# A change to a kernel

A Trainium2 kernel in raw Bass. Each change is traced through the code before it is run; then its result is given, and at the end why.

## The inputs

From the reference program:

~~~python
kernel_name = 'mk_vit_tower_postln_d1_tok_img768_r4_ded6db'
~~~

The reference program's inputs, by name, type and shape:

~~~text
x: float32 [64, 3, 224, 224]
L0_tok_Wp: float32 [192, 768]
L0_tok_bp: float32 [192]
L0_attn_bias: float32 []
L0_attn_Wq: float32 [192, 192]
L0_attn_bq: float32 [192]
L0_attn_Wk: float32 [192, 192]
L0_attn_bk: float32 [192]
L0_attn_Wv: float32 [192, 192]
L0_attn_bv: float32 [192]
L0_attn_Wo: float32 [192, 192]
L0_attn_bo: float32 [192]
L0_ffn_slots: float32 [64, 192]
L0_ffn_scale: float32 [64]
L0_ffn_fc1_weight: float32 [64, 192, 768]
L0_ffn_fc1_bias: float32 [64, 768]
L0_ffn_fc2_weight: float32 [64, 768, 192]
L0_ffn_fc2_bias: float32 [64, 192]
L0_ffn_norm_weight: float32 [192]
~~~

## The kernel

This version passes the check below. Parts that the changes do not touch are left out, as marked.

~~~python
from contextlib import ExitStack
from collections import namedtuple
import concourse.bass as bass
from concourse import mybir
F32 = mybir.dt.float32
BF16 = mybir.dt.bfloat16
ALU = mybir.AluOpType
ACT = mybir.ActivationFunctionType
AX_X = mybir.AxisListType.X
NB, NTOK, D = 64, 196, 192
PATCH = 768
HEADS, HD = 12, 16
NS, F = 64, 768
TT = 2
TP = NTOK // TT
KT = 2
KP = D // KT
# ... lines 18 to 23 left out
PARTS = 3
# ... lines 25 to 28 left out
SBUF_WORDS = 53200
NPAIR = NS // 2
At = namedtuple("At", "n half par")
def nxt(b):
    return At(b.n + 1, b.half + b.par % 2, (b.par + 1) % 2)
def prv(b):
    return At(b.n - 1, b.half - 1 + b.par % 2, (b.par + 1) % 2)
def at(n):
    return At(n, n // 2, n % 2)
def later(b, n):
# ... lines 39 to 46 stand in the diff
LOWEST = -3.4028234e38
Ringed = namedtuple("Ringed", "n half par turn ring")
def ringed(i, u):
    return Ringed(RING * i + u, 2 * i + u // 2, u % 2, i + u // RING, u % RING)
class Step:
    def __init__(self, i, u):
        self.i, self.u = i, u
    def has(self, lag):
        return not isinstance(self.i, int) or 0 <= RING * self.i + self.u - lag < NPAIR
    def back(self, lag):
        return ringed(self.i, self.u - lag)
def route(engine, step):
    for n in range(-1, 2 * RING):
        step(Step(n // RING, n % RING))
    with engine.Fori(2, NPAIR // RING - 1) as i:
        for u in range(RING):
            step(Step(i, u))
    for u in range(RING + 4):
        step(Step(NPAIR // RING - 1, u))
class Layout:
    def __init__(self, arena, start):
        self.arena, self.at = arena, start
    def take(self, parts, *dims):
# ... lines 70 to 72 left out
        ap = self.arena[0:parts, self.at:self.at + size]
# ... lines 74 to 80 left out
    def take_bf16(self, parts, *dims):
# ... lines 82 to 86 left out
        return self.take(parts, size // 2).bitcast(BF16).rearrange(
            f"p ({' '.join(names)}) -> p {' '.join(names)}", **kw)
def vit_tower(nc, x, wp, bp, attn_bias, wqk, bqk, wv, bv, wo, bo, slots, scale, w1, w2, b2,
              norm_w, norm_c, ident_d, out):
    qk_dram = nc.dram_tensor("qk_parts", (2, MT, PARTS, 128, NTOK), BF16, kind="Internal").ap()
    lc_dram = nc.dram_tensor("logit_coefficients", (NB, NTOK), F32, kind="Internal").ap()
    y2_dram = nc.dram_tensor("slot_outputs", (NPAIR, 2, NB, D), F32, kind="Internal").ap()
    with ExitStack() as ctx:
        def sem(name):
            return ctx.enter_context(nc.semaphore(name))
        arena = ctx.enter_context(nc.sbuf_tensor("arena", [128, SBUF_WORDS], F32))
# ... lines 98 to 104 left out
        bp_c = keep.take(128, 2)
        nw_c = keep.take(KP, KT)
        bqk_c = keep.take(128, MT)
        slwT = keep.take(KP, KT, NS)
# ... lines 109 to 117 left out
        y_words, c_words, w_words = KT * NB * NS, NPAIR * NTOK, 2 * KT * F + 2 * FK * D
        big_at = SBUF_WORDS - (y_words + c_words + 2 * w_words)
        big = Layout(arena, big_at)
        comb = big.take(128, NPAIR, NTOK)
        yT = big.take(KP, KT, NB, NS)
        w_at = big.at
        w1_s, w2_s = [], []
        for _ in range(2):
            w1_s.append(big.take(KP + 1, 2, 2, KT, F // 2))
            w2_s.append(big.take(128, 2, FK, D))
        assert tab.at <= big_at
        p1 = Layout(arena, big_at)
        xs = [p1.take(128, PK, NTOK) for _ in range(2)]
        wp_s = p1.take(128, PK, D)
        wqk_s = p1.take(KP, KT, MT * 128)
        wv_s = p1.take(KP, KT, D)
        wo_s = p1.take(128, 2, D)
        hT = [p1.take(KP, KT, NTOK) for _ in range(2)]
        parts = [p1.take_bf16(128, n, PARTS, NTOK) for n in (2, 1)]
        rest = [p1.take(128, n, NTOK) for n in (2, 1)]
        stacks = [[p1.take_bf16(STACK, HEADS, NTOK) for _ in range(2)] for _ in range(2)]
        vz = [p1.take(TP, TT, PAIRS * 4, HD) for _ in range(2)]
        sig = p1.take(TP, PAIRS, 2, TT, NTOK)
        aT = p1.take(128, 2, NTOK)
# ... lines 142 to 152 left out
        hT2 = [p2.take(KP, 2, KT, NTOK) for _ in range(2)]
        lcb = [p2.take(128, NTOK) for _ in range(2)]
        zs = [p2.take(128, NTOK) for _ in range(2)]
        pt = [p2.take(128, NTOK) for _ in range(2)]
# ... lines 157 to 164 left out
        yst = [p3.take(KP + 1, KT, 2, NB) for _ in range(2)]
# ... lines 166 to 170 left out
        cst = [p4.take(128, NTOK) for _ in range(RING)]
# ... lines 172 to 178 left out
        ps_av, ps_x, ps_y, ps_z = bank(4), bank(5), bank(6), bank(7)
        def tiles(b, p, n):
            return b[0:p, 0:2 * n].rearrange("p (t n) -> p t n", t=2)
        const_in = sem("const_in")
        x_in = [sem("x_in0"), sem("x_in1")]
        (tok_done, hT_ready, qk01_done, qk2_done, qk01_high, qk2_high, qk01_rest, qk2_rest, qk01_mid, qk2_mid, qk01_parts,
         qk2_parts, v_done, v_ready, tr_done,
         hb_ready, sc_done, sig_done, av_done, aT_ready, o_done, r_ready, st_ready, mv_ready, u_ready,
         ss_ready, kept) = (sem(n) for n in (
             "tok_done", "hT_ready", "qk01_done", "qk2_done", "qk01_high", "qk2_high", "qk01_rest", "qk2_rest", "qk01_mid",
# ... lines 189 to 195 stand in the diff
            "tables_dve", "tables_act", "slT_done", "slwT_ready"))
        lcT_done, lcT_ready, lc_out = sem("lcT_done"), sem("lcT_ready"), sem("lc_out")
        lc_in = [sem("lc_in0"), sem("lc_in1")]
        h1_ready = [sem("h1_ready0"), sem("h1_ready1")]
        (h1_kept, hT2_done, hT2_ready, lg_done, zs_ready, nmt_ready, zr_done, mx_ready, zm_ready,
         ez_ready, sm_ready, rc_ready, en_ready, pt_ready, rzt_ready, pn_ready, d_done, dr_ready, e_done,
         comb_ready, y_done, ys_ready, yT_done, yT_ready) = (sem(n) for n in (
             "h1_kept", "hT2_done", "hT2_ready", "lg_done", "zs_ready", "nmt_ready", "zr_done",
             "mx_ready", "zm_ready", "ez_ready", "sm_ready", "rc_ready", "en_ready", "pt_ready",
             "rzt_ready", "pn_ready", "d_done", "dr_ready", "e_done", "comb_ready", "y_done", "ys_ready",
             "yT_done", "yT_ready"))
        w1_in = [[sem(f"w1_in{q}_{half}") for half in range(2)] for q in range(2)]
        w2_in = [[sem(f"w2_in{q}_{half}") for half in range(2)] for q in range(2)]
        b2_in, y2_biased = sem("b2_in"), sem("y2_biased")
        (yst_ready, ones_set, fc1_half, fc1_done, hid_ready, hidT_done, hidT_ready, fc2_half, fc2_done,
         y2_ready) = (sem(n) for n in (
             "yst_ready", "ones_set", "fc1_half", "fc1_done", "hid_ready", "hidT_done", "hidT_ready",
             "fc2_half", "fc2_done", "y2_ready"))
        y2_out = [sem("y2_out0"), sem("y2_out1")]
        y2_in = [sem(f"y2_in{u}") for u in range(RING)]
        (cst_ready, cm_done, rf_ready, st4_ready, mv4_ready, sd4_ready, rs4_ready, nm4_ready, ob_ready) = (
            sem(n) for n in ("cst_ready", "cm_done", "rf_ready", "st4_ready", "mv4_ready", "sd4_ready",
                             "rs4_ready", "nm4_ready", "ob_ready"))
        out_done = [sem(f"out_done{u}") for u in range(RING)]
        consts = [
            (wp_s, wp), (bp_c, bp), (wqk_s, wqk), (bqk_c, bqk),
# ... lines 222 to 225 left out
        for tile, row in ((bv_b, bv), (bo_b, bo), (nw_b, norm_w)):
            for t in range(TT):
                consts.append((tile[:, t, :], row.rearrange("(a d) -> a d", a=1).to_broadcast([TP, D])))
        CONSTS = 16 * len(consts)
# ... lines 230 to 232 left out
        def _(sp):
# ... lines 234 to 237 left out
            def restack(b, fresh=False):
                for w, made in ((0, qk01_parts), (1, qk2_parts)):
                    if w == 0 and not fresh:
                        sp.wait_ge(stack_in[b.par], 16 * 2 * len(Q_STACK) * b.half)
                    sp.wait_ge(made, b.n + 1)
                    sp.dma_start(qk_dram[b.par, (0, 2)[w]:(2, MT)[w]].rearrange("m c p n -> p (m c) n"),
                                 parts[w].rearrange("p m c n -> p (m c) n")).then_inc(parts_out[w], 16)
                if not fresh:
# ... lines 246 to 248 left out
                for w, order in ((0, Q_STACK), (1, K_STACK)):
                    src = qk_dram[b.par].rearrange("m c (w f h) n -> c w f m (h n)", w=2, f=HD)
                    for i, part in enumerate(order):
                        sp.dma_start(stacks[w][b.par][HD * i:HD * (i + 1)].rearrange("p (m h) n -> p m (h n)", m=MT),
                                     src[part, w]).then_inc(stack_in[b.par], 16)
            for n in range(2):
                sp.dma_start(xs[n], x[n]).then_inc(x_in[n], 16)
                for tile, src in (consts[0:4] if n == 0 else consts[4:]):
                    sp.dma_start(tile, src).then_inc(const_in, 16)
            def step(b, more=True, fresh=False):
                if more:
                    load_x(nxt(nxt(b)))
                restack(b, fresh)
            step(at(0), fresh=True)
            step(at(1), fresh=True)
            with sp.Fori(1, NB // 2 - 1) as i:
                step(At(2 * i, i, 0))
                step(At(2 * i + 1, i, 1))
            step(at(NB - 2), more=False)
            step(at(NB - 1), more=False)
            def load_w1(j):
                for half, used in enumerate((fc1_half, fc1_done)):
                    if later(j, 2):
                        sp.wait_ge(used, j.n - 1)
                    sp.dma_start(w1_s[j.par][:, half].rearrange("p s k f -> p s (k f)"),
                                 w1[bass.ds(2 * j.n, 2), half].rearrange("s p k f -> p s (k f)")
                                 ).then_inc(w1_in[j.par][half], 16)
            def load_w2(j):
                for half, used in enumerate((fc2_half, fc2_done)):
                    if later(j, 2):
                        sp.wait_ge(used, j.n - 1)
                    ks = slice(half * (FK // 2), (half + 1) * (FK // 2))
                    sp.dma_start(w2_s[j.par][:, :, ks, :].rearrange("p s k d -> p s (k d)"),
                                 w2[bass.ds(2 * j.n, 2), :, ks, :].rearrange("s p k d -> p s (k d)")
                                 ).then_inc(w2_in[j.par][half], 16)
# ... lines 284 to 287 left out
            def load_lc(p):
                if later(p, 2):
                    sp.wait_ge(zs_ready, p.n - 1)
                for u in range(2):
                    sp.dma_start(lcb[p.par][NS * u:NS * u + NS, :],
                                 lc_dram[bass.ds(2 * p.n + u, 1), :].to_broadcast([NS, NTOK])
# ... lines 294 to 301 left out
            with sp.Fori(1, NPAIR // 2) as i:
                load_lc(At(2 * i, i, 0))
                load_lc(At(2 * i + 1, i, 1))
# ... lines 305 to 311 left out
            def step(j, w1_too=True):
                ahead = nxt(nxt(j))
                if w1_too:
                    load_w1(nxt(ahead))
                load_w2(ahead)
                store_y2(j)
            with sp.Fori(0, NPAIR // 2 - 2) as i:
                step(At(2 * i, i, 0))
                step(At(2 * i + 1, i, 1))
            step(at(NPAIR - 4))
            step(at(NPAIR - 3), w1_too=False)
# ... lines 323 to 328 left out
            def load_y2(i):
                if later(i, RING):
# ... lines 331 to 337 left out
            with sp.Fori(1, NPAIR // RING) as i:
# ... lines 339 to 342 left out
        @block.tensor
        def _(pe):
            mm, tr = nc.tensor.matmul, nc.tensor.transpose
            def tok(b, part):
                if part == 0:
                    if b.par == 0:
                        for landed in x_in:
                            pe.wait_ge(landed, 16 * (b.half + 1))
                    if later(b, 2):
# ... lines 352 to 357 stand in the diff
                            mm(ps_x[64 * u:64 * u + 64, NTOK:2 * NTOK], wp_s[:, k, 128:D], xs[u][:, k, :],
                               start=k == 0, stop=k == PK - 1)
                ks = range(PK) if b.par == 0 else range(part * (PK // 2), (part + 1) * (PK // 2))
                if b.par == 1 or part == 1:
                    for k in ks:
                        last = mm(ps_x[:, 0:NTOK], wp_s[:, k, 0:128], xs[b.par][:, k, :],
                                  start=k == 0, stop=k == PK - 1)
                if part == 1:
                    last.then_inc(tok_done, 1)
            def qk_tiles(b, tiles_in, bankap, done):
                for i, m in enumerate(tiles_in):
                    for k in range(KT):
                        last = mm(bankap[:, i * NTOK:(i + 1) * NTOK], wqk_s[:, k, m * 128:(m + 1) * 128],
                                  hT[b.par][:, k, :], start=k == 0, stop=k == KT - 1)
                last.then_inc(done, 1)
            def qk01(b):
                pe.wait_ge(hT_ready, b.n + 1)
                if later(b, 3):
                    pe.wait_ge(r_ready, b.n - 2)
                elif b.n == 1:
                    pe.wait_ge(qk01_rest, 1)
                qk_tiles(b, (0, 1), ps_y, qk01_done)
            def qk2(b):
                if later(b, 2):
                    pe.wait_ge(hb_ready, b.n)
                elif b.n == 1:
                    pe.wait_ge(qk2_rest, 1)
                qk_tiles(b, (2,), ps_z, qk2_done)
            def by_token(lhs, w, bankap, done):
                o = tiles(bankap, TP, D)
                for t in range(TT):
                    for k in range(KT):
                        last = mm(o[:, t, :], lhs[:, k, t * TP:(t + 1) * TP], w[:, k, :],
                                  start=k == 0, stop=k == KT - 1)
# ... lines 392 to 397 stand in the diff
            def h_transposed1(b):
                pe.wait_ge(qk2_rest, max(b.n + 1, 2) if isinstance(b.n, int) else b.n + 1)
                if not later(b, 2) and b.n == 1:
                    pe.wait_ge(hb_ready, 1)
                o = tiles(ps_z, TP, D)
                for t in range(TT):
                    for k in range(KT):
                        last = tr(o[:, t, k * KP:(k + 1) * KP], hT[b.par][:, k, t * TP:(t + 1) * TP],
                                  ident[0:KP, 0:KP])
                last.then_inc(tr_done, 1)
            def scores(b, g, first=False):
                if g == 0:
                    pe.wait_ge(stack_in[b.par], 16 * 2 * len(Q_STACK) * (b.half + 1))
                if not (first and g < 2):
                    pe.wait_ge(sig_done, 6 * b.n + g - 1)
                q_st, k_st = stacks[0][b.par], stacks[1][b.par]
                for a in range(2):
                    h = 2 * g + a
                    for t in range(TT):
                        last = mm(ps_sc[g % 2][0:TP, a, t * NTOK:(t + 1) * NTOK],
                                  k_st[:, h, t * TP:(t + 1) * TP], q_st[:, h, :],
                                  start=True, stop=True)
                last.then_inc(sc_done, 1)
            def attend(b, half, first=False):
                pe.wait_ge(sig_done, 6 * b.n + (4, 6)[half])
                if half == 0:
                    pe.wait_ge(v_ready, b.n + 1)
                    if not first:
                        pe.wait_ge(aT_ready, b.n)
                def strip(c, g, a, t, start, stop):
                    vt = vz[b.par][:, t, 4 * g + 2 * a:4 * g + 2 * a + 2, :]
                    return mm(ps_av[32 * c:32 * c + 32, half * NTOK:(half + 1) * NTOK],
                              vt.rearrange("p a f -> p (a f)"), sig[:, g, a, t, :], start=start, stop=stop)
                if half == 0:
                    for a in range(2):
                        for t in range(TT):
                            for c in range(STRIPS):
                                last = strip(c, c, a, t, a == 0 and t == 0, a == 1 and t == TT - 1)
                else:
                    for t in range(TT):
                        for c in range(STRIPS):
                            last = strip(c, STRIPS + c // 2, c % 2, t, t == 0, t == TT - 1)
                last.then_inc(av_done, 1)
            def o_proj(b):
                pe.wait_ge(aT_ready, b.n + 1)
                pe.wait_ge(qk01_rest, min(b.n + 3, NB) if isinstance(b.n, int) else b.n + 3)
                by_token(aT, wo_s, ps_y, o_done)
            def step(b, first=False, project_next=True, value_next=True):
                ahead = nxt(nxt(b))
                scores(b, 0, first)
                if not first:
                    attend(prv(b), 1)
                if value_next:
                    values(nxt(b))
                scores(b, 1, first)
                if value_next:
                    h_transposed1(nxt(b))
                if project_next:
                    tok(ahead, 0)
                scores(b, 2)
                if project_next:
                    tok(ahead, 1)
                scores(b, 3)
                if not first:
                    o_proj(prv(b))
                scores(b, 4)
                attend(b, 0, first)
                if project_next:
                    qk01(ahead)
                scores(b, 5)
                if project_next:
                    qk2(ahead)
            pe.wait_ge(const_in, CONSTS)
            for n in range(2):
                for part in range(2):
                    tok(at(n), part)
                qk01(at(n))
                qk2(at(n))
            values(at(0))
            h_transposed1(at(0))
            step(at(0), first=True)
            with pe.Fori(0, NB // 2 - 2) as i:
                step(At(2 * i + 1, i, 1))
                step(At(2 * i + 2, i + 1, 0))
            step(at(NB - 3))
            step(at(NB - 2), project_next=False)
            step(at(NB - 1), project_next=False, value_next=False)
            attend(at(NB - 1), 1)
            o_proj(at(NB - 1))
            pe.wait_ge(r_ready, NB)
# ... lines 488 to 491 left out
            for k in range(KT):
                last = tr(ps_y[0:KP, k * NS:(k + 1) * NS], slot_sq[:, k * KP:(k + 1) * KP], ident[0:NS, 0:NS])
            last.then_inc(slT_done, 1)
            pe.wait_ge(slwT_ready, 1)
            def h_transposed(p):
                for s in h1_ready:
                    pe.wait_ge(s, p.n + 1)
                if later(p, 1):
                    pe.wait_ge(hT2_ready, p.n)
                for u in range(2):
                    o = tiles(bank(u), KP, NTOK)
                    for k in range(KT):
                        for t in range(TT):
                            last = tr(o[:, k, t * TP:(t + 1) * TP], h1s[p.ring][:, u, t, k * KP:(k + 1) * KP],
                                      ident[0:TP, 0:TP])
                last.then_inc(hT2_done, 1)
            def logits(p):
                pe.wait_ge(hT2_ready, p.n + 1)
                if later(p, 1):
                    pe.wait_ge(zs_ready, p.n)
                for k in range(KT):
                    for u in range(2):
                        last = mm(bank(2)[NS * u:NS * u + NS, 0:NTOK], slwT[:, k, :], hT2[p.par][:, u, k, :],
                                  start=k == 0, stop=k == KT - 1)
                last.then_inc(lg_done, 1)
            def logit_rows(p):
                pe.wait_ge(zs_ready, p.n + 1)
                if later(p, 1):
# ... lines 520 to 523 left out
            def weights_transposed(p):
                pe.wait_ge(pn_ready, p.n + 1)
                if later(p, 1):
# ... lines 527 to 531 left out
                if later(p, 1):
# ... lines 533 to 536 left out
            def slot_inputs(p):
                pe.wait_ge(dr_ready, p.n + 1)
                if later(p, 1):
# ... lines 540 to 545 left out
            def y_transposed(p):
                pe.wait_ge(ys_ready, p.n + 1)
                if later(p, 1):
                    pe.wait_ge(yT_ready, p.n)
                for k in range(KT):
                    last = tr(bank(7)[0:KP, 2 * NS * k:2 * NS * (k + 1)], ys[p.par][:, k * KP:(k + 1) * KP], ident)
# ... lines 552 to 561 left out
            def fc1(j, fresh=False):
                pe.wait_ge(yst_ready, j.n + 1)
                if not fresh:
                    pe.wait_ge(hid_ready, j.n - 1)
                for half in range(2):
                    pe.wait_ge(w1_in[j.par][half], 16 * (j.half + 1))
                    for k in range(KT):
                        K = KP + 1 if k == KT - 1 else KP
                        for s in range(2):
                            last = mm(bank(2 * j.par + half)[64 * s:64 * s + 64, 0:F // 2],
                                      yst[j.par][0:K, k, s, :],
                                      w1_s[j.par][0:K, half, s, k, :],
                                      start=k == 0, stop=k == KT - 1)
                    last.then_inc((fc1_half, fc1_done)[half], 1)
            def hidden_transposed(j):
                pe.wait_ge(hid_ready, j.n + 1)
                if later(j, 1):
# ... lines 579 to 582 left out
            def fc2(j):
                pe.wait_ge(hidT_ready, j.n + 1)
                if later(j, 1):
                    pe.wait_ge(y2_ready, j.n)
                for half in range(2):
                    pe.wait_ge(w2_in[j.par][half], 16 * (j.half + 1))
                    for k in range(half * (FK // 2), (half + 1) * (FK // 2)):
# ... lines 590 to 592 left out
                    last.then_inc((fc2_half, fc2_done)[half], 1)
            def expert(j, last=False, fresh=False):
                hidden_transposed(j)
                if not last:
                    fc1(nxt(j), fresh)
                fc2(j)
            fc1(at(0), fresh=True)
            expert(at(0), fresh=True)
            with pe.Fori(0, NPAIR // 2 - 1) as i:
                expert(At(2 * i + 1, i, 1))
                expert(At(2 * i + 2, i + 1, 0))
            expert(at(NPAIR - 1), last=True)
            def combine(i):
                pe.wait_ge(y2_biased, i.n + 1)
                pe.wait_ge(cst_ready, i.n + 1)
                if later(i, RING):
# ... lines 609 to 619 left out
            with pe.Fori(1, NPAIR // RING) as i:
                for u in range(RING):
                    combine(ringed(i, u))
        @block.scalar
        def _(act):
            fn = nc.scalar.activation
            def sigmoid(b, g, first=False):
                act.wait_ge(sc_done, 6 * b.n + g + 1)
                if not first:
                    act.wait_ge(av_done, 2 * b.n + g // STRIPS - 1)
                fn(sig[:, g].rearrange("p a t n -> p a (t n)"), ps_sc[g % 2][0:TP, :, 0:TT * NTOK],
                   ACT.Sigmoid, bias=abias, scale=float(D) ** -0.5).then_inc(sig_done, 1)
            def h_out(b):
# ... lines 633 to 645 stand in the diff
                    act.wait_ge(parts_out[w], 16 * b.n)
                for i in range((2, 1)[w]):
                    m = 2 * w + i
                    last = fn(parts[w][:, i, 0, :], (ps_y, ps_z)[w][:, i * NTOK:(i + 1) * NTOK],
                              ACT.Identity, bias=bqk_c[:, m:m + 1])
                last.then_inc((qk01_high, qk2_high)[w], 1)
            def step(b, first=False, project_next=True):
                ahead = nxt(nxt(b))
                for g in range(3):
                    sigmoid(b, g, first)
# ... lines 656 to 661 stand in the diff
                sigmoid(b, 5, first)
                if project_next:
                    high_part(ahead, 1)
# ... lines 665 to 670 stand in the diff
            with act.Fori(0, NB // 2 - 2) as i:
                step(At(2 * i + 1, i, 1))
                step(At(2 * i + 2, i + 1, 0))
            step(at(NB - 3))
            step(at(NB - 2), project_next=False)
            step(at(NB - 1), project_next=False)
            act.wait_ge(tables_dve, 1)
            fn(lcoef, tmp, ACT.Sqrt).then_inc(tables_act, 1)
            act.wait_ge(tables_dve, 2)
            fn(slot_s[:, 1:2], slot_s[:, 0:1], ACT.Sqrt).then_inc(tables_act, 1)
            act.wait_ge(tables_dve, 7)
            fn(lcoef, tmp, ACT.Sqrt).then_inc(tables_act, 1)
            fn(ssu, ssu, ACT.Sqrt).then_inc(tables_act, 1)
            def normalise(p):
                if later(p, 4):
                    act.wait_ge(y_done, p.n - 3)
                    act.wait_ge(h1_kept, p.n - 3)
                for t in range(TT):
                    row = bass.ds(4 * p.n + t, 1)
                    last = fn(h1s[p.ring][:, 0, t, :], res[:, row, :].rearrange("p a d -> p (a d)"),
                              ACT.Identity, bias=nmr[:, row], scale=rstd[:, row])
                last.then_inc(h1_ready[0], 1)
            def hT2_out(p):
                act.wait_ge(hT2_done, p.n + 1)
                if later(p, 2):
                    act.wait_ge(lg_done, p.n - 1)
                fn(hT2[p.par].rearrange("p u k n -> p u (k n)"),
                   bank(0, 2).rearrange("p (u n) -> p u n", u=2)[0:KP, :, 0:KT * NTOK],
                   ACT.Identity).then_inc(hT2_ready, 1)
            def exp_slots(p):
                act.wait_ge(zm_ready, p.n + 1)
                fn(ez[p.par], ez[p.par], ACT.Exp).then_inc(ez_ready, 1)
            def exp_tokens(p):
                act.wait_ge(nmt_ready, p.n + 1)
                if later(p, 2):
                    act.wait_ge(d_done, p.n - 1)
                fn(pt[p.par], zs[p.par], ACT.Exp, bias=nmt[p.par], accum_out=zt[p.par]).then_inc(pt_ready, 1)
            def comb_out(p):
                act.wait_ge(e_done, p.n + 1)
                fn(comb[:, bass.ds(p.n, 1), :].rearrange("p a n -> p (a n)"),
                   bank(5)[:, 0:NTOK], ACT.Copy).then_inc(comb_ready, 1)
            def y_out(p):
                act.wait_ge(y_done, p.n + 1)
                if later(p, 2):
                    act.wait_ge(yT_done, p.n - 1)
                fn(ys[p.par], bank(6)[:, 0:D], ACT.Copy).then_inc(ys_ready, 1)
            def yT_out(p):
                act.wait_ge(yT_done, p.n + 1)
                for k in range(KT):
                    last = fn(yT[:, k, bass.ds(2 * p.n, 2), :].rearrange("p u s -> p (u s)"),
                              bank(7)[0:KP, 2 * NS * k:2 * NS * (k + 1)], ACT.Copy, scale=nw_c[:, k:k + 1])
# ... lines 722 to 729 left out
            def gelu(j):
                act.wait_ge(fc1_done, j.n + 1)
                if later(j, 1):
                    act.wait_ge(hidT_done, j.n)
                fn(hid.rearrange("p (h f) -> p h f", h=2),
# ... lines 735 to 737 left out
            with act.Fori(0, NPAIR // 2 - 1) as i:
                gelu(At(2 * i + 1, i, 1))
                gelu(At(2 * i + 2, i + 1, 0))
            gelu(at(NPAIR - 1))
            def root(i):
                act.wait_ge(mv4_ready, i.n + 1)
                fn(sd4[i.ring], mv4[i.ring][:, :, 1], ACT.Sqrt, bias=eps_c).then_inc(sd4_ready, 1)
            def final(i):
                act.wait_ge(nm4_ready, i.n + 1)
                if later(i, RING):
                    act.wait_ge(out_done[i.ring], 16 * i.turn)
                for t in range(4):
                    last = fn(ob[i.ring][:, t, :], rf[i.ring][:, t, :], ACT.Identity,
                              bias=nm4[i.ring][:, t:t + 1], scale=rs4[i.ring][:, t:t + 1])
# ... lines 752 to 758 left out
            with act.Fori(1, NPAIR // RING - 1) as i:
# ... lines 760 to 767 left out
        def _(pool):
            copy = nc.gpsimd.tensor_copy
            nc.gpsimd.memset(eps_c, EPS)
            for v in vz:
                last = nc.gpsimd.memset(v, 0.0)
            last.then_inc(vz_zero, 1)
            def keep_rows(b):
                pool.wait_ge(r_ready, b.n + 1)
                copy(res[:, bass.ds(2 * b.n, 2), :], rt[b.par]).then_inc(kept, 1)
                pool.wait_ge(mv_ready, b.n + 1)
# ... lines 778 to 802 stand in the diff
                        pool.wait_ge(s, RING * i + u + 1)
                    copy(res[:, bass.ds(2 * TT * (RING * i + u), 2 * TT), :],
                         h1s[u].rearrange("p u t d -> p (u t) d")).then_inc(h1_kept, 1)
            pool.wait_ge(yT_ready, NPAIR)
            pool.wait_ge(comb_ready, NPAIR)
            pool.wait_ge(h1_kept, NPAIR)
            for n, y in enumerate(yst):
                nc.gpsimd.memset(y[KP:KP + 1], 1.0).then_inc(ones_set, 1)
                pool.wait_ge(ones_set, n + 1)
            def stage_y(j, fresh=False):
                if not fresh:
                    pool.wait_ge(fc1_done, j.n - 1)
                for k in range(KT):
                    last = copy(yst[j.par][0:KP, k], yT[:, k, :, bass.ds(2 * j.n, 2)].rearrange("p b s -> p s b"))
# ... lines 817 to 819 left out
            with pool.Fori(1, NPAIR // 2) as i:
                stage_y(At(2 * i, i, 0))
                stage_y(At(2 * i + 1, i, 1))
            def stage_c(i):
                if later(i, RING):
                    pool.wait_ge(cm_done, i.n - RING + 1)
                copy(cst[i.ring], comb[:, bass.ds(i.n, 1), :].rearrange("p a n -> p (a n)")).then_inc(cst_ready, 1)
# ... lines 827 to 833 left out
            with pool.Fori(1, NPAIR // RING) as i:
# ... lines 835 to 837 left out
        def _(dve):
            v = nc.vector
            def rests(b, w):
                done, ready = (qk01_high, qk2_high)[w], (qk01_rest, qk2_rest)[w]
                dve.wait_ge(done, b.n + 1)
                if later(b, 1):
                    dve.wait_ge((qk01_parts, qk2_parts)[w], b.n)
                for i in range((2, 1)[w]):
                    m = 2 * w + i
                    last = v.scalar_tensor_tensor(out=rest[w][:, i, :],
                                                  in0=(ps_y, ps_z)[w][:, i * NTOK:(i + 1) * NTOK],
# ... lines 849 to 856 stand in the diff
                dve.wait_ge(v_done, b.n + 1)
                if later(b, 2):
                    dve.wait_ge(av_done, 2 * b.n - 2)
                dst = vz[b.par].rearrange("p t (g a) f -> p (t g) a f", a=4)[:, :, 0:4:3, :]
                v.tensor_tensor(dst, ps_x[0:TP, 0:TT * D].rearrange("p (g a f) -> p g a f", a=2, f=HD),
                                bv_b.rearrange("p t (g a f) -> p (t g) a f", a=2, f=HD),
                                ALU.add).then_inc(v_ready, 1)
            def h_rows(b):
                dve.wait_ge(tr_done, b.n + 1)
                v.tensor_tensor(hb[b.par], tiles(ps_z, TP, D), bo_b, ALU.add).then_inc(hb_ready, 1)
            def attention_out(b, first=False):
                dve.wait_ge(av_done, 2 * b.n + 2)
# ... lines 869 to 880 stand in the diff
                last.then_inc(st_ready, 1)
                apart(dve, vz_zero, 1)
                dve.wait_ge(st_ready, b.n + 1)
                for t in range(TT):
                    last = v.bn_aggr(mvt[b.par][:, t, :], st[:, t, :])
                last.then_inc(mv_ready, 1)
                dve.wait_ge(mv_ready, b.n + 1)
                for t in range(TT):
                    last = v.scalar_tensor_tensor(out=ut[:, t, :], in0=rt[b.par][:, t, :],
                                                  scalar=mvt[b.par][:, t, 0:1], in1=nw_b[:, t, :],
                                                  op0=ALU.subtract, op1=ALU.mult)
                last.then_inc(u_ready, 1)
                dve.wait_ge(u_ready, b.n + 1)
                for t in range(TT):
                    last = v.tensor_tensor_reduce(out=ut[:, t, :], in0=ut[:, t, :], in1=ut[:, t, :], scale=1.0,
                                                  scalar=0.0, op0=ALU.mult, op1=ALU.add,
                                                  accum_out=sst[b.par][:, t:t + 1])
                last.then_inc(ss_ready, 1)
                dve.wait_ge(ss_ready, b.n + 1)
            def step(b, first=False, early=False, project_next=True, value_next=True):
                if not first:
                    attention_out(prv(b), first=early and b.n == 1)
# ... lines 903 to 924 stand in the diff
            step(at(1), early=True)
            step(at(2), early=True)
            with dve.Fori(1, NB // 2 - 2) as i:
                step(At(2 * i + 1, i, 1))
                step(At(2 * i + 2, i + 1, 0))
            step(at(NB - 3))
# ... lines 931 to 936 stand in the diff
                made[0] += 1
                ins.then_inc(tables_dve, 1)
                dve.wait_ge(tables_dve, made[0])
            def rooted(n):
                dve.wait_ge(tables_act, n)
            dve.wait_ge(kept, 3 * NB)
            table(v.tensor_scalar(tmp, mv[:, :, 1], EPS, None, ALU.add))
            table(v.tensor_tensor_reduce(out=slot_sq, in0=slot_rows, in1=slot_rows, scale=1.0, scalar=0.0,
                                         op0=ALU.mult, op1=ALU.add, accum_out=slot_s[:, 0:1]))
# ... lines 946 to 968 left out
            for k in range(KT):
                last = v.tensor_scalar(slwT[:, k, :], ps_y[0:KP, k * NS:(k + 1) * NS], nw_c[:, k:k + 1], None,
                                       ALU.mult)
            last.then_inc(slwT_ready, 1)
            def normalise(p):
                if later(p, 4):
# ... lines 975 to 981 left out
            def logits_waits(p):
                dve.wait_ge(lg_done, p.n + 1)
                dve.wait_ge(lc_in[p.par], 32 * p.half + 32)
                if later(p, 2):
                    dve.wait_ge(zr_done, p.n - 1)
                    dve.wait_ge(pt_ready, p.n - 1)
            def logits_out(p):
                v.tensor_tensor_reduce(out=zs[p.par], in0=bank(2)[:, 0:NTOK], in1=lcb[p.par], scale=1.0,
# ... lines 990 to 993 left out
            def slot_max(p):
# ... lines 995 to 998 left out
                if later(p, 2):
# ... lines 1000 to 1018 left out
            def dispatch_rows(p):
                dve.wait_ge(d_done, p.n + 1)
                if later(p, 2):
# ... lines 1022 to 1033 left out
            def hidden_out(j):
                dve.wait_ge(hidT_done, j.n + 1)
                if later(j, 1):
# ... lines 1037 to 1039 left out
            def y2_rows(j, fresh=False):
                dve.wait_ge(fc2_done, j.n + 1)
                if not fresh:
                    dve.wait_ge(y2_out[j.par], 16 * j.half)
                v.tensor_copy(y2o[j.par], bank(6)[:, 0:D]).then_inc(y2_ready, 1)
            def expert(j, fresh=False):
                hidden_out(j)
                y2_rows(j, fresh)
            expert(at(0), True)
            expert(at(1), True)
            with dve.Fori(1, NPAIR // 2) as i:
                expert(At(2 * i, i, 0))
                expert(At(2 * i + 1, i, 1))
            def pair(i, first=False, last=False):
                if not last:
                    dve.wait_ge(cm_done, i.n + 1)
                    if later(i, RING):
# ... lines 1057 to 1061 left out
                if not first:
# ... lines 1063 to 1070 left out
                if not first:
# ... lines 1072 to 1074 left out
                if not last:
                    apart(dve, vz_zero, 1)
# ... lines 1077 to 1081 left out
            for u in range(RING):
                pair(ringed(0, u), first=u == 0)
            with dve.Fori(1, NPAIR // RING) as i:
# ... lines 1085 to 1087 left out
def kernel(**inputs):
# ... lines 1089 to 1093 left out
    def rows(w, tiles):
        return w.reshape(tiles, w.shape[0] // tiles, -1).transpose(1, 0, 2)
    def by_head(w):
        return w.reshape(-1, MT, 1, HPT, HD).transpose(0, 1, 2, 4, 3)
    w1 = a["L0_ffn_fc1_weight"].reshape(NS, KT, KP, 2, F // 2)
    b1 = np.zeros((NS, 2, 1, KT, F // 2), w1.dtype)
    b1[:, :, 0, KT - 1] = a["L0_ffn_fc1_bias"].reshape(NS, 2, F // 2)
    turned = np.r_[0:KP, D - (128 - KP):D, KP:D - (128 - KP)]
# ... lines 1102 to 1105 left out
    arrays = {
        "x": x.reshape(NB, PK, 128, NTOK).transpose(0, 2, 1, 3),
# ... lines 1108 to 1124 left out
        "norm_c": a["L0_ffn_norm_weight"].reshape(KT, KP).T,
# ... lines 1126 to 1129 left out
    for name, arr in arrays.items():
        arr = np.ascontiguousarray(arr)
        feeds[f"in_{name}"] = arr
        aps.append(nc.dram_tensor(f"in_{name}", arr.shape, mybir.dt.from_np(arr.dtype), kind="ExternalInput").ap())
    out = nc.dram_tensor("out", (NB, NTOK, D), F32, kind="ExternalOutput").ap()
# ... lines 1135 to 1137 left out
~~~

## The check

Each version is built for the chip and then run in the instruction-level simulator with its race detector on. The run must end, and the outputs must be finite and agree with the reference within bounds. A version can fail by a data race, a semaphore race, a deadlock, NaN or inf, wrong values, a read of memory that it has not written, or a refusal by the build. The simulator fills memory that was never written with NaN and refuses most reads of bytes that still belong to an earlier tile. The race detector takes semaphore waits and drains, with what follows from them, as order. Queue order serves between TensorE's matmuls and transposes, except in the row-tile case below; on another engine it does not order a compute instruction's write after an earlier compute instruction's read, whatever the distance. It also counts as data races, when nothing orders them, two engines on one PSUM bank and 32-partition quadrant, reads included; two matmuls from different row tiles of one tiling mode into one bank and quadrant; and two Pool instructions in which different Q7 cores both read or both write the same 16 partitions, the cores being counted from each operand's start partition. A wait on an engine's compute instruction covers its earlier compute instructions. Most reads of SBUF or PSUM bytes last written under another tensor's name are refused, padding included.

## Change 1, to the kernel above

~~~diff
--- before.py
+++ after.py
@@ -39,8 +39,6 @@
     return not isinstance(b.n, int) or b.n >= n
 def apart(engine, done, value):
     engine.wait_ge(done, value)
-def count(engine, value):
-    return value if isinstance(value, int) else engine.to_reg(value)
 SLOTS_AT = 16
 LCOEF_AT = 13
 RING = 4
@@ -189,7 +187,7 @@
              "qk2_mid", "qk01_parts", "qk2_parts", "v_done",
              "v_ready", "tr_done", "hb_ready", "sc_done", "sig_done", "av_done", "aT_ready", "o_done",
              "r_ready", "st_ready", "mv_ready", "u_ready", "ss_ready", "kept"))
-        vz_zero = sem("vz_zero")
+        vz_zero, next_ready = sem("vz_zero"), sem("next_ready")
         parts_out = [sem("qk01_parts_out"), sem("qk2_parts_out")]
         stack_in = [sem("stack_in0"), sem("stack_in1")]
         tables_dve, tables_act, slT_done, slwT_ready = (sem(n) for n in (
@@ -352,6 +350,7 @@
                         pe.wait_ge(v_ready, b.n)
                     elif b.n == 1:
                         pe.wait_ge(hT_ready, 1)
+                        pe.wait_ge(next_ready, 1)
                 if b.par == 0 and part == 0:
                     for k in range(PK):
                         for u in range(2):
@@ -392,6 +391,8 @@
                 last.then_inc(done, 1)
             def values(b):
                 pe.wait_ge(hT_ready, max(b.n + 1, 2) if isinstance(b.n, int) else b.n + 1)
+                if b.par == 0:
+                    pe.wait_ge(next_ready, b.half + 1)
                 if not later(b, 2) and b.n == 1:
                     pe.wait_ge(v_ready, 1)
                 by_token(hT[b.par], wv_s, ps_x, v_done)
@@ -633,13 +634,16 @@
                 act.wait_ge(tok_done, b.n + 1)
                 if later(b, 2):
                     act.wait_ge(tr_done, b.n)
-                moves = [(b.par, slice(0, KP), 0, slice(0, KP), 0), (b.par, slice(64, KP), 1, slice(KP, 128), 0)]
+                moves = [(slice(0, KP), 0, slice(0, KP), 0), (slice(64, KP), 1, slice(KP, 128), 0)]
                 if b.par == 0:
-                    moves += [(u, slice(0, 64), 1, slice(64 * u, 64 * u + 64), 1) for u in range(2)]
-                for image, dst, tile, src, part in moves:
-                    last = fn(hT[image][dst, tile, :], ps_x[src, part * NTOK:(part + 1) * NTOK], ACT.Identity,
+                    moves.append((slice(0, 64), 1, slice(0, 64), 1))
+                for dst, tile, src, part in moves:
+                    last = fn(hT[b.par][dst, tile, :], ps_x[src, part * NTOK:(part + 1) * NTOK], ACT.Identity,
                               bias=bp_c[src, part:part + 1])
                 last.then_inc(hT_ready, 1)
+            def next_h_out(b):
+                fn(hT[1][0:64, 1, :], ps_x[64:128, NTOK:2 * NTOK], ACT.Identity,
+                   bias=bp_c[64:128, 1:2]).then_inc(next_ready, 1)
             def high_part(b, w):
                 act.wait_ge((qk01_done, qk2_done)[w], b.n + 1)
                 if later(b, 1):
@@ -656,6 +660,8 @@
                 if project_next:
                     h_out(ahead)
                 sigmoid(b, 3, first)
+                if project_next and ahead.par == 0:
+                    next_h_out(ahead)
                 sigmoid(b, 4, first)
                 if project_next:
                     high_part(ahead, 0)
@@ -665,6 +671,8 @@
             act.wait_ge(const_in, CONSTS)
             for n in range(2):
                 h_out(at(n))
+                if n == 0:
+                    next_h_out(at(n))
                 high_part(at(n), 0)
                 high_part(at(n), 1)
             step(at(0), first=True)
@@ -778,25 +786,9 @@
                 copy(mv[:, bass.ds(2 * b.n, 2), :], mvt[b.par]).then_inc(kept, 1)
                 pool.wait_ge(ss_ready, b.n + 1)
                 copy(ssu[:, bass.ds(2 * b.n, 2)], sst[b.par]).then_inc(kept, 1)
-            def middle_part(b):
-                made_n = count(pool, b.n + 1)
-                for w, (rests, mid) in enumerate(((qk01_rest, qk01_mid), (qk2_rest, qk2_mid))):
-                    apart(pool, const_in, CONSTS)
-                    pool.wait_ge(rests, made_n)
-                    copy(parts[w][:, :, 1, :], rest[w]).then_inc(mid, 1)
-            for n in range(2):
-                middle_part(at(n))
-            middle_part(at(2))
-            with pool.Fori(1, NB // 2 - 1) as i:
-                for b in (At(2 * i, i, 0), At(2 * i + 1, i, 1)):
-                    keep_rows(prv(prv(b)))
-                    middle_part(nxt(b))
-            for b in (at(NB - 2), at(NB - 1)):
-                keep_rows(prv(prv(b)))
-                if b.n < NB - 1:
-                    middle_part(nxt(b))
-            keep_rows(at(NB - 2))
-            keep_rows(at(NB - 1))
+            with pool.Fori(0, NB // 2) as i:
+                keep_rows(At(2 * i, i, 0))
+                keep_rows(At(2 * i + 1, i, 1))
             with pool.Fori(0, NPAIR // RING) as i:
                 for u in range(RING):
                     for s in h1_ready:
@@ -849,8 +841,11 @@
                                                   scalar=bqk_c[:, m:m + 1], in1=parts[w][:, i, 0, :],
                                                   op0=ALU.add, op1=ALU.subtract)
                 last.then_inc(ready, 1)
-            def low_part(b, w):
-                dve.wait_ge((qk01_mid, qk2_mid)[w], b.n + 1)
+            def lower_parts(b, w):
+                mid = (qk01_mid, qk2_mid)[w]
+                dve.wait_ge((qk01_rest, qk2_rest)[w], b.n + 1)
+                v.tensor_copy(parts[w][:, :, 1, :], rest[w]).then_inc(mid, 1)
+                dve.wait_ge(mid, b.n + 1)
                 v.tensor_tensor(parts[w][:, :, 2, :], rest[w], parts[w][:, :, 1, :], ALU.subtract
                                 ).then_inc((qk01_parts, qk2_parts)[w], 1)
             def v_out(b):
@@ -869,12 +864,13 @@
                 if not first:
                     dve.wait_ge(o_done, b.n)
                 v.tensor_copy(aT, tiles(ps_av, 128, NTOK)).then_inc(aT_ready, 1)
-            def finish(b, early=False):
+            def residual(b, early=False):
                 dve.wait_ge(o_done, b.n + 1)
                 dve.wait_ge(hb_ready, b.n + 1)
                 if not early:
                     dve.wait_ge(kept, 3 * b.n - 3)
                 v.tensor_tensor(rt[b.par], tiles(ps_y, TP, D), hb[b.par], ALU.add).then_inc(r_ready, 1)
+            def finish(b):
                 dve.wait_ge(r_ready, b.n + 1)
                 for t in range(TT):
                     last = v.bn_stats(st[:, t, :], rt[b.par][:, t, :])
@@ -903,22 +899,22 @@
                 if value_next:
                     v_out(nxt(b))
                 if not first:
-                    finish(prv(b), early=early)
+                    residual(prv(b), early=early)
                 if value_next:
                     h_rows(nxt(b))
+                if not first:
+                    finish(prv(b))
                 if project_next:
                     ahead = nxt(nxt(b))
                     for w in range(2):
                         rests(ahead, w)
-                    for w in range(2):
-                        low_part(ahead, w)
+                        lower_parts(ahead, w)
             dve.wait_ge(const_in, CONSTS)
             dve.wait_ge(vz_zero, 1)
             for n in range(2):
-                rests(at(n), 0)
-                rests(at(n), 1)
-                low_part(at(n), 0)
-                low_part(at(n), 1)
+                for w in range(2):
+                    rests(at(n), w)
+                    lower_parts(at(n), w)
             v_out(at(0))
             h_rows(at(0))
             step(at(0), first=True)
@@ -931,6 +927,7 @@
             step(at(NB - 2), project_next=False)
             step(at(NB - 1), project_next=False, value_next=False)
             attention_out(at(NB - 1))
+            residual(at(NB - 1))
             finish(at(NB - 1))
             made = [0]
             def table(ins):
~~~

### Trace

1. The hunks in order.
   - `count` is removed.
   - Semaphore `next_ready` is added.
   - `tok` for image 1 gains a wait on `next_ready` 1.
   - `values` gains, for even images, a wait on `next_ready` `b.half + 1`.
   - `h_out` now writes only `hT[b.par]`. `next_h_out` writes `hT[1][0:64, 1, :]` from `ps_x[64:128, NTOK:2*NTOK]`. It is called after sigmoid 3 and in the prologue.
   - Pool loses `middle_part`, and `keep_rows` runs in one plain loop.
   - DVE `low_part` becomes `lower_parts`, which also makes `parts[w][:, :, 1, :]`.
   - `finish` is split into `residual` (reads `ps_y` and `hb`, writes `rt`) and `finish`. `h_rows` (writes `hb`) now stands between them.
   - `rests` and `lower_parts` alternate per `w`.
   - The tail gains a `residual(at(NB - 1))` call.

2. `next_ready` counts. Increments come at image 0 in the prologue, then in step(0) for image 2, and so on to step(60) for image 62, which makes 32. `values(at(0))` waits for 1. In step(1), `values` of image 2 has half 1 and waits for 2, which step(0) supplies. In the loop, b = At(2i+1, i, 1) has nxt half i+1 and waits for i+2, the increment from image 2i+2. In step(61), `values(62)` waits for 32. All of these can be met, by one engine in order.

3. Can PE overwrite `ps_x` while `next_h_out` still reads it? After even image `ahead` is projected, the next PE write to `ps_x` is `values(ahead)` in the following step, and `pe.wait_ge(next_ready, b.half + 1)` holds it. In the prologue that write is `tok(at(1), 0)`, held by `pe.wait_ge(next_ready, 1)`. The read itself follows `act.wait_ge(tok_done, b.n + 1)` in `h_out`, earlier on ACT. This place is ordered.

4. Can `next_h_out` overwrite `hT[1]` while image b+1 is still being read? In even step b, `ahead` is b+2, and `h_out(ahead)` waits `tr_done` b+2. That is the increment of `h_transposed1(b+1)`, the last PE reader, issued after `values(b+1)`. For readers of the new bytes, `qk01` of the odd image waits `hT_ready` n+1, an increment from a later ACT instruction. A wait on an engine's compute instruction covers its earlier compute instructions, so both directions hold. The operand is 64 partitions from a PSUM start of 64 to an SBUF start of 0, the same operand that the removed `u = 1` move used.

5. Deadlock on ACT or PE: `next_h_out` adds no wait of its own. Sigmoid 3 needs `scores(b, 3)`, which PE issues after `tok(ahead, 1)`, and `values(ahead)` comes only in the next step. No cycle appears.

6. `lower_parts`: the waits are `(qk01_rest, qk2_rest)[w]` b.n+1, then the copy increments `mid`, then `dve.wait_ge(mid, b.n + 1)`, then the subtraction. The read of `parts[w][:, :, 1, :]` therefore follows its write. Is the previous DMA out of `parts` finished before the copy? `rests` waited `qk01_high` or `qk2_high`, and ACT's `high_part` waited `parts_out[w]` at 16*b.n first. Is `rest[w]` rewritten under a reader? `rests` waits `(qk01_parts, qk2_parts)[w]` b.n, which covers both earlier readers. The copy is an SBUF float32 to SBUF bf16 copy on VectorE, a legal cast.

7. Prologue and `qk01(2)`: PE has no wait of its own for `ps_y` there, but `h_transposed1(at(0))` waits `qk2_rest` 2. The new DVE order still puts `rests(at(1), 0)` before `rests(at(1), 1)`, so that wait covers the `ps_y` reads.

8. Pool: the removed waits are on `const_in`, `qk01_rest` and `qk2_rest`; they guarded only the removed copies. `keep_rows(n)` waits `r_ready`, `mv_ready` and `ss_ready` at n+1. Its increments total 3*64, matching `dve.wait_ge(kept, 3 * NB)`. `residual(n)` waits `kept` 3n-3, so `keep_rows(n-2)` has finished before `rt[n.par]` is overwritten. `finish(n)` comes later on DVE, so `mvt` and `sst` have that same cover.

9. The split of `finish`. With b = 1, the DVE sequence is:
   - `attention_out(at(0))`;
   - `v_out(at(2))`;
   - `residual(at(0))`, which issues `v.tensor_tensor(rt[b.par], tiles(ps_y, TP, D), hb[b.par], ALU.add).then_inc(r_ready, 1)` and reads `hb[0]`;
   - `h_rows(at(2))`, which issues `dve.wait_ge(tr_done, b.n + 1)` and then `v.tensor_tensor(hb[b.par], tiles(ps_z, TP, D), bo_b, ALU.add)`;
   - `finish(at(0))`, which begins `dve.wait_ge(r_ready, b.n + 1)`.

   Image 2 has parity 0, so `h_rows` writes the same `hb[0]`. In general `nxt` and `prv` both give parity (par + 1) % 2, so the two always meet in one buffer.

10. Does anything order that write after the read? Before the change, `finish(prv(b))` held `dve.wait_ge(r_ready, b.n + 1)` and stood ahead of `h_rows`, which closed the pair. Now that wait comes after the write. The only wait between them is `tr_done` 3 for image 2. Its increment is on `h_transposed1(at(2))`, issued by PE in step(1) before `scores(b, 2)`. `residual(at(0))` cannot start until `o_done` 1 from `o_proj(at(0))`, which PE issues later, after `scores(b, 3)`. So `tr_done` 3 says nothing about the read of `hb[0]`; it precedes the instruction that enables that read.

11. Does VectorE's own queue close it? The Trainium skill's VectorE page describes a drain after each operation as a start-to-start gap and not a fence on data visibility. The check's rule is narrower still: on an engine other than TensorE, queue order does not order a write after an earlier read. The `hb_ready` wait in `residual` precedes the read, and `kept` is skipped in step(1) because `early` is set. In later steps `kept` too is waited for before the read. The pair stays unordered in step(1) and in each later step that calls `h_rows` after a `residual`.

12. Remaining places after the split. `qk01(ahead)` waits `r_ready` b, supplied by `residual(b-1)`, which depends on nothing later. `qk2(ahead)` waits `hb_ready` b+2 from `h_rows`, ahead of `rests`. Single buffers `st` and `ut` keep their `mv_ready` and `ss_ready` waits. The tail's `residual(at(NB - 1))` followed by `finish` is in order. None of these hangs.

13. Weighing: the handoff of the odd image's rows and the move of the middle part to DVE are closed by their waits. The one fault is the write of `hb` in `h_rows(at(2))` against the read in `residual(at(0))`. It does not depend on timing, since no wait between the two covers the read on any schedule, and it arises in step(1), near the start. The values would probably come out right, but the detector should report a data race on `hb[0]` in SBUF.

Verdict before the run: it fails with a data race (chance of passing: 5 in 100).

### Result

The version failed with a data race.

~~~text
RaceCondition: Single-core race (core 0)
WRITE(arena) without proper synchronization with prior op READ(arena) which is DVE instruction #28, but this WRITE is only synchronized with DVE instructions through #27.
Prior Instruction I-3403 : DVE TensorTensor wait:S[hb_ready]>=1 out=[dt.float32@arena_set+48534:[[53200, 98], [1, 384]]] in=[dt.float32@psum_set+3072:[[4096, 98], [1, 384]], dt.float32@arena_set+46614:[[53200, 98], [1, 384]]] op=AluOpType.add  update:S[r_ready]++1
Current Instruction I-3405 : DVE TensorTensor wait:S[tr_done]>=3 out=[dt.float32@arena_set+46614:[[53200, 98], [1, 384]]] in=[dt.float32@psum_set+3584:[[4096, 98], [1, 384]], dt.float32@arena_set+47766:[[53200, 98], [1, 384]]] op=AluOpType.add  update:S[hb_ready]++1
~~~

## Trying a fix

Steps 9 to 11 already found this fault: I-3403 is `residual(at(0))`, reading `hb[0]` at arena+46614 as DVE #28, and I-3405 is `h_rows(at(2))`, whose `tr_done` >= 3 leaves that address ordered only through #27.

~~~diff
--- before.py
+++ after.py
@@ -859,4 +859,6 @@
             def h_rows(b):
                 dve.wait_ge(tr_done, b.n + 1)
+                if later(b, 2):
+                    dve.wait_ge(r_ready, b.n - 1)
                 v.tensor_tensor(hb[b.par], tiles(ps_z, TP, D), bo_b, ALU.add).then_inc(hb_ready, 1)
             def attention_out(b, first=False):
~~~

`h_rows(c)` overwrites the buffer that `residual(c - 2)` read, and that residual raises `r_ready` to c - 1, the count now awaited. It stands directly before on DVE, and its own needs, `o_done` c - 1, `hb_ready` c - 1 and, unless `early` is set, `kept` 3c - 9, are issued without `h_rows(c)`, so no cycle forms. Images 0 and 1 have no earlier reader. The split and its order remain. The main risk is a second fault beyond step(1) that this race hid; the printed waits show none. Chance of passing: 90 in 100.

The patched version passed the check.

The run confirms that the patched version passes the check, as the forecast expected; it was not run on a chip. The patch cures the fault: each later write of `hb` now waits for the read before it. It keeps the split. `finish` still needs its own `r_ready` wait where `value_next=False` skips `h_rows`.

## Why change 1 failed

The rule is the check's: outside TensorE, queue order does not order a write after an earlier read, so a semaphore wait or a drain, or what follows from them, must supply that order. Before the change `finish(prv(b))` stood whole ahead of `h_rows`, and its `r_ready` wait protected the buffer.

Harm on a chip is unsettled: the Trainium skill's VectorE page measures stale same-engine reads after writes, and the case here is a write after a read.

The trace in hindsight. Step 10 decided it, on the pair that step 9 named.

Step 11 is false in one place: "In later steps `kept` too is waited for before the read." `step(at(2), early=True)` also passes `early` to `residual`, so `kept` is skipped in step(1) and step(2) and first waited for in step(3). The conclusion is unaffected.

The failing run leaves open step 13's guess that the values would come out right. The patched version ran to its end, which bears out step 12's claim that nothing hangs, with the added wait in place.

To carry over. When a function is split and another write is moved between its halves, check whether the wait that ordered that write after an earlier same-engine read went into the later half, and trace whether any wait that remains ahead of the write covers the read. A wait that merely stands between the two, as `tr_done` does here, is not enough.
